# A change to a kernel

A Trainium2 kernel in raw Bass. Each change is traced through the code before it is run; then its result is given, and at the end why.

## The inputs

From the reference program:

~~~python
kernel_name = 'mk_gnn_resnorm_d1_gnn_r8_23a17b'
~~~

The reference program's inputs, by name, type and shape:

~~~text
x: float32 [12500, 160]
src: int32 [400000]
dst: int32 [400000]
edge_attr_4: float32 [400000, 4]
edge_attr_64: float32 [400000, 64]
node_vec1: float32 [12500, 1]
L0_gnn_lin1_ws: float32 [64, 64]
L0_gnn_lin1_wv: float32 [32, 32]
L0_gnn_fc_w1: float32 [64, 64]
L0_gnn_fc_w2: float32 [64, 224]
L0_gnn_sc_ws: float32 [64, 96]
L0_gnn_sc_wv: float32 [32, 32]
L0_gnn_lin2_ws: float32 [96, 96]
L0_gnn_lin2_wv: float32 [128, 32]
~~~

## The kernel

This version passes the check below. Parts that the changes do not touch are left out, as marked.

~~~python
from contextlib import ExitStack
import numpy as np
import concourse.bass as bass
from concourse import mybir
F32 = mybir.dt.float32
I32 = mybir.dt.int32
ALU = mybir.AluOpType
ACT = mybir.ActivationFunctionType
AX = mybir.AxisListType
ds = bass.ds
P = 128
N, E = 12500, 400000
S, V, HID = 64, 32, 64
F = S + 3 * V
SO = S + V
WN = 2 * S + 3 * V
PW = 14 * V
K4 = 4
AW = F
TW = AW - P
EPS = 1e-5
TILES = 3128
EP = TILES * P
QT = 4
QUADS = TILES // QT
W = 32
W8 = 8
CHECKS = 9
RING = 8
ROUNDS = QUADS // RING
# ... lines 31 to 36 stand in the diff
SRC_FIRST = 128
E4_FIRST = E4_ROUNDS * RING * QT
E4_PIECES = 8
E4_PIECE = (TILES - E4_FIRST) // E4_PIECES
assert E4_FIRST + E4_PIECES * E4_PIECE == TILES and REST % 2 == 0
NBLK = (N + P - 1) // P
REAL = -(-E // P)
LAST_REAL = REAL - (QUADS - 1) * QT
EARLY_QUAD = QUADS - 2
SPARE_FREE = QUADS - REST + 2
# ... lines 47 to 52 stand in the diff
B5X, B4Z, B2A, B5Y, B2B, B4X, B5Z, B4Y, B3X, B1A = 0, 1, 2, 3, 4, 5, 6, 8, 9, 12
PICK = [(B3X, 1), (B2A, 1), (B5X, 2), (B5X, 1)]
LOW_AT = V * PICK[1][0]
LOW_STEP = V * (PICK[0][0] - PICK[1][0])
HIGH = V * (PICK[2][0] + 5 * PICK[2][1] - 1)
# ... lines 58 to 63 stand in the diff
def lin2_rows():
    rows = []
    for k in range(K4):
        first, step = PICK[k]
        for j in range(5):
            block, a = first + step * j, k - 1
            if block in (B1A, B1A + 1):
                rows.append((block - B1A, None, C_S))
            elif block in (B4X, B4Y, B4Z):
                assert (B4X, B4Y, B4Z)[a] == block
                rows.append((2, None, C_S * 3 ** -0.5))
            elif block in (B2A, B2B):
                rows.append((int(block == B2B), a, C_V))
            elif block in range(B3X, B3X + 3):
                rows.append((2, block - B3X, C_V))
            else:
                c = (B5X, B5Y, B5Z).index(block)
                i = 3 - a - c
                rows.append((3, i, C_V * 2 ** -0.5 * (1 if (c - i) % 3 == 1 else -1)))
    return rows
class Shared:
    pass
def picked(prod, k):
    first, step = PICK[k]
# ... lines 88 to 94 left out
def setup_block(nc, io, m):
    with ExitStack() as ctx:
        def sb(name, shape, dt=F32):
# ... lines 98 to 107 stand in the diff
        iot = sb("iot", [P, P], I32)
        iotf = sb("iotf", [P, P])
        iotk = sb("iotk", [P, K4], I32)
        iotp = sb("iotp", [1, 2, P], I32)
        rowp = sb("rowp", [1, 2, P])
        place = sb("place", [P, 3])
        far = sb("far", [P, K4])
        dist = sb("dist", [P, W])
        iotw = sb("iotw", [P, W], I32)
        ones = sb("ones", [P, P])
        l1v = sb("l1v", [P, V])
        l2s = sb("l2s", [P, 3, SO])
        l2v = sb("l2v", [P, 4, V])
        scv = sb("scv", [3 * V, V])
        lw1 = sb("lw1", [P, P])
        lw1z = sb("lw1z", [P, 2 * V])
# ... lines 124 to 146 stand in the diff
        s_row = sem("place_rows_ready")
        s_place = sem("places_ready")
# ... lines 149 to 161 stand in the diff
            r = slice(V * i, V * i + V)
            loads += [(l2s[r, :, :], io["lin2_ws"].rearrange("(q r) d -> r q d", r=V)),
                      (l2v[r, :, :], io["lin2_wv"].rearrange("(q r) d -> r q d", r=V))]
        for i in range(3):
            loads.append((scv[V * i:V * i + V, :], io["sc_wv"]))
        late = []
        for half in range(2):
            r = slice(S * half, S * half + S)
            at = 0
            for src, width in W_ORDER:
# ... lines 172 to 205 stand in the diff
            nc.gpsimd.iota(iot[:], pattern=[[1, P]], base=0, channel_multiplier=-1).then_inc(s_iota, 1)
            nc.gpsimd.iota(iotp[:, 0, :], pattern=[[0, P // W8], [1, W8]], base=0, channel_multiplier=0).then_inc(s_iota, 1)
            nc.gpsimd.iota(iotp[:, 1, :], pattern=[[0, K4], [1, K4], [0, W8]], base=0, channel_multiplier=0).then_inc(s_iota, 1)
            nc.gpsimd.iota(iotk[:], pattern=[[1, K4]], base=0, channel_multiplier=0).then_inc(s_iota, 1)
            nc.gpsimd.iota(iotw[:], pattern=[[1, W]], base=0, channel_multiplier=0).then_inc(s_iota, 1)
            nc.gpsimd.iota(iotr[:], pattern=[[P, ROUNDS - 1]], base=P, channel_multiplier=0).then_inc(s_iota, 1)
# ... lines 212 to 221 stand in the diff
            def then(ins):
                ins.then_inc(s_dve, 1)
                step[0] += 1
                dve.wait_ge(s_dve, step[0])
# ... lines 226 to 234 left out
            for i in range(K4):
                r = slice(V * i, V * i + V)
# ... lines 237 to 316 stand in the diff
            def keep_warm(columns):
                nc.tensor.matmul(psf[:, 0:columns], ones[:], wide[:, 0:columns], start=True, stop=True)
# ... lines 319 to 384 stand in the diff
            return ctx.enter_context(nc.sbuf_tensor(name, shape, dt))
        def sem(name):
            return ctx.enter_context(nc.semaphore(name))
# ... lines 388 to 395 stand in the diff
        aggsb = sb("aggsb", [P, 2, AW])
        ag = sb("nag", [P, K4 * AW])
# ... lines 398 to 408 left out
        before = sb("before", [P, P])
# ... lines 410 to 414 left out
        psw = [ctx.enter_context(nc.psum_tensor(f"psw{b}", [P, QT, 256], F32)) for b in range(2)]
        psx = ctx.enter_context(nc.psum_tensor("psx", [P, 2 * CH], F32))
        pst = ctx.enter_context(nc.psum_tensor("pst_e", [P, 512], F32))
        psd = ctx.enter_context(nc.psum_tensor("psd", [P, 512], F32))
        psg = ctx.enter_context(nc.psum_tensor("psg", [P, 512], F32))
        win = psd[:, 0:W8]
        shift = psd[:, W8:W8 + P]
# ... lines 422 to 430 left out
        stores_seen = sem("stores_seen")
        rows_loaded = [sem(f"rows_loaded{u}") for u in range(RING)]
# ... lines 433 to 508 left out
        late = psum_bufs(input_bufs(Shared(), ag[:], xin[:], turned[:]), psx[:], psx[:, 0:P], psx[:, 0:2 * SO])
# ... lines 510 to 521 left out
        def _(sp):
# ... lines 523 to 571 left out
            with sp.Else():
# ... lines 573 to 589 left out
                sp.wait_ge(g_added, 16 * TILES)
# ... lines 591 to 596 left out
                node_store(NBLK - 1, LASTN, main)
                sp.wait_ge(n_out, 16 * NBLK)
# ... lines 599 to 604 stand in the diff
                    pool.wait_ge(tiles_summed, summed)
                t = q * QT + j
                if t == SRC_FIRST:
                    pool.wait_ge(src_loaded, 16)
# ... lines 609 to 618 stand in the diff
                    pool.sem_inc(g_seen, 1)
                    nc.gpsimd.indirect_dma_start(
                        out=rows[:, 0, :], out_offset=None, in_=m.h,
                        in_offset=bass.IndirectOffsetOnAxis(ap=idx[:, 0:1], axis=0)).then_inc(g_rows, 16)
                    pool.wait_ge(g_copy, t + 1)
                    pool.sem_inc(g_seen, 1)
                    nc.gpsimd.indirect_dma_start(
                        out=m.agg, out_offset=bass.IndirectOffsetOnAxis(ap=row[:, 0:1], axis=0),
                        in_=gsum[:], in_offset=None, compute_op=ALU.add).then_inc(g_added, 16)
        @block.scalar
        def _(act):
            miss = act.value_load(m.misses[0:1, 0:1], min_val=0, max_val=CHECKS * P)
# ... lines 631 to 636 stand in the diff
                act.wait_ge(hid_summed, r + 1)
                if free:
                    act.wait_ge(w_ready, 2 * r)
                nc.scalar.activation(hid[:], psx[:], ACT.Silu, scale=HID ** -0.5).then_inc(hid_ready, 1)
                if following:
                    load(r + 1)
            def copy_out(q, i, b, free):
# ... lines 644 to 646 left out
                for k in range(K4):
                    r = slice(W * k, W * k + W)
                    ins = nc.scalar.activation(aggsb[r, b, :], joined(psg[r, :], k), ACT.Copy)
# ... lines 650 to 653 left out
            def store(q, i, b, u, free):
                at = act.snap(bases[u], min_val=0, max_val=N - 1)
                act.wait_ge(agg_copied, q + 1)
                act.sem_inc(stores_seen, 1)
                if b:
                    act.wait_ge(agg_stored[0], 16 * (i + 1))
                elif free:
                    act.wait_ge(agg_stored[1], 16 * i)
                act.sem_inc(stores_seen, 1)
                act.dma_start(m.agg[ds(at, W), :].rearrange("n (k c) -> k n c", k=K4),
                              aggsb[:, b, :]).then_inc(agg_stored[b], 16)
# ... lines 665 to 749 left out
        def _(dve):
            miss = dve.value_load(m.misses[0:1, 0:1], min_val=0, max_val=CHECKS * P)
            def window_hits(I, u):
                tiles = ds((I * RING + u) * QT, 2 * QT)
# ... lines 754 to 760 stand in the diff
                    dve.wait_ge(tiles_summed, q - PRING + 1)
                if b == 0:
                    window_hits(I, u)
                if b == 0:
                    dve.wait_ge(hot_ready, RING // 2 * I + u // 2 + 1)
                nc.vector.tensor_tensor(
                    sel[:, q % PRING, :, :, :], hot[:, u // 2 % 2, QT * b:QT * b + QT, :].unsqueeze(2).to_broadcast([P, QT, K4, W8]),
                    m.e4[:, ds(q * QT, QT), :].unsqueeze(3).to_broadcast([P, QT, K4, W8]), ALU.mult)
                if tiles < QT:
# ... lines 770 to 776 stand in the diff
                    dve.wait_ge(quad_summed, q - PRING + 1)
                nc.vector.tensor_tensor(
                    shifts[:, q % PRING, :, :, :].rearrange("p h k n -> p h (k n)"),
                    shift.unsqueeze(1).to_broadcast([P, 2, P]),
                    m.off[:, ds(q, 1), :].rearrange("p o h -> p (o h)").unsqueeze(2).to_broadcast([P, 2, P]),
                    ALU.is_equal).then_inc(shifts_ready, 1)
            def node_residual(k, width, bufs, following):
# ... lines 784 to 788 left out
                nc.vector.tensor_scalar(bufs.gate[r, :], bufs.tanh_g[r, :], 0.5, 0.5, ALU.mult, ALU.add).then_inc(n_gate, 1)
# ... lines 790 to 806 left out
            def node_normalise(k, width, bufs, stored):
# ... lines 808 to 811 left out
                dve.sem_inc(n_tick, 1)
                nc.vector.reciprocal(bufs.rstd[r, :], bufs.rstd[r, :]).then_inc(n_rstd, 1)
                dve.wait_ge(n_rstd, k + 1)
                nc.vector.tensor_scalar(bufs.yn[r, :], bufs.y[r, :], bufs.aggr[r, 0:1], bufs.rstd[r, :], ALU.subtract, ALU.mult).then_inc(n_norm, 1)
# ... lines 816 to 820 left out
            def node_all(k, width, stored):
                node_finish(k, width, main, stored)
# ... lines 823 to 829 stand in the diff
                        node_stats(R - 3, P, main)
                    if finishing and u == 4:
# ... lines 832 to 836 left out
            with dve.If(miss == 0):
                nc.vector.tensor_copy(win, m.win[:, 0:W8])
                nc.vector.tensor_copy(shift, m.shift[:].rearrange("p k n -> p (k n)")).then_inc(kept, 1)
# ... lines 840 to 865 left out
                    def then(ins):
                        ins.then_inc(g_step, 1)
                        step[0] += 1
                        dve.wait_ge(g_step, t * STEPS + step[0])
# ... lines 870 to 940 left out
            def keep_warm(times):
                for n in range(times):
                    nc.tensor.matmul(pst[:, 0:256], m.ident[:], tsum[:, 0, 0:256], start=True, stop=True)
# ... lines 944 to 1010 left out
def build(nc, io):
    with ExitStack() as ctx:
        def sb(name, shape, dt=F32):
            return ctx.enter_context(nc.sbuf_tensor(name, shape, dt))
# ... lines 1015 to 1017 left out
        m.src = sb("src_cols", [P, TILES], I32)
        m.dst = sb("dst_cols", [P, TILES], I32)
        m.local = sb("dst_in_window", [P, TILES])
        m.e4 = sb("e4_cols", [P, TILES, K4])
        m.base = sb("window_base", [1, QUADS], I32)
        m.off = sb("tile_offset", [P, QUADS, 2])
        m.misses = sb("misses", [1, 1], I32)
        m.a = sb("a_cols", [P, NBLK])
        m.ahalf = sb("a_half", [P, NBLK])
        m.ident = sb("ident", [P, P])
        m.earlier = sb("earlier", [P, P])
        m.win = sb("win", [P, W])
        m.shift = sb("shift", [P, K4, W])
        m.spare = sb("spare", [P, 1], I32)
        m.fc1 = sb("fc1", [P, P])
        m.fc2 = sb("fc2", [P, 2 * 256])
        m.mscs = sb("mscs", [S, SO])
        m.mscv = sb("mscv", [3 * V, 3 * V])
# ... lines 1036 to 1041 stand in the diff
           L0_gnn_fc_w2, L0_gnn_sc_ws, L0_gnn_sc_wv, L0_gnn_lin2_ws, L0_gnn_lin2_wv):
    import concourse.bacc as bacc
    from concourse.bass_utils import run_bass_kernel_spmd
    x, src, dst = np.asarray(x), np.asarray(src), np.asarray(dst)
    e4, es = np.asarray(edge_attr_4), np.asarray(edge_attr_64)
    def padded(x, row):
        return np.concatenate([x, np.repeat(row, EP - E, axis=0)])
    src, dst = padded(src, src[-1:]), padded(dst, dst[-1:])
    e4, es = padded(e4, np.zeros_like(e4[:1])), padded(es, np.zeros_like(es[:1]))
    xT = np.concatenate([x[:, :S].T, x[:, S:].reshape(N, V, 3).transpose(2, 1, 0).reshape(3 * V, N)])
    chunks = -(-NBLK // CB)
    whole = N // (CB * P) * (CB * P)
    def strided(x):
        rows = x.shape[0]
        return np.concatenate([x[:, :whole].reshape(rows, whole // (CB * P), P, CB).transpose(0, 1, 3, 2).reshape(rows, whole), x[:, whole:]], axis=1)
    xq = strided(xT)
    a = np.concatenate([np.asarray(node_vec1).reshape(1, N), np.zeros((1, NBLK * P - N), xT.dtype)], axis=1)
    xz = np.concatenate([xq[P:F], np.zeros((V, chunks * CB * P - N), xT.dtype)], axis=1)
    xp = np.concatenate([xT, np.zeros((F, NBLK * P - N), xT.dtype)], axis=1).reshape(F, NBLK, P).transpose(1, 0, 2)
# ... lines 1061 to 1067 stand in the diff
        "e4T": e4.reshape(TILES, P, K4).transpose(1, 0, 2),
        "esP": es.reshape(QUADS, 2, 2, P, S).transpose(2, 4, 0, 1, 3).reshape(2 * S, QUADS * CH),
# ... lines 1070 to 1074 left out
    io, launch = {}, {}
    for name, a in arrays.items():
        a = np.ascontiguousarray(a)
        launch[f"in_{name}"] = a
        io[name] = nc.dram_tensor(f"in_{name}", a.shape, mybir.dt.from_np(a.dtype), kind="ExternalInput").ap()
# ... lines 1080 to 1082 left out
~~~

## The check

Each version is built for the chip and then run in the instruction-level simulator with its race detector on. The run must end, and the outputs must be finite and agree with the reference within bounds. A version can fail by a data race, a semaphore race, a deadlock, NaN or inf, wrong values, a read of memory that it has not written, or a refusal by the build. The simulator fills memory that was never written with NaN and refuses most reads of bytes that still belong to an earlier tile.

## Change 1, to the kernel above

~~~diff
--- before.py
+++ after.py
@@ -31,6 +31,7 @@
 REST = QUADS - ROUNDS * RING
 GROUP = 2
 PRING = 4
+LOOSE = 6 * RING
 QE = QT * P
 CH = QE // 2
 E4_ROUNDS = 4
@@ -47,6 +48,7 @@
 assert 0 < LAST_REAL <= QT and REST == 6 and ROUNDS == NBLK - 1
 LASTN = N - (NBLK - 1) * P
 CB = 4
+SLOTS = 8
 AGG_ROWS = 99 * P
 SPARE = N + W
 W_ORDER = [(64, 64), (192, 32), (160, 32), (128, 32), (0, 64)]
@@ -58,6 +60,16 @@
 assert LOW_STEP >= AW and HIGH >= V * (PICK[3][0] + 5 * PICK[3][1])
 CHUNKS = K4 * F // P
 CHUNKED = NBLK // CB * CB
+XW = F + 1
+HCHUNKS = NBLK // CB
+AHEAD = RING
+XBEFORE = [6, 9, 11, 14, 16, 19, 21, 24]
+UNITS = [unit for c in range(HCHUNKS + 1) for unit in [("h", c)] + [("x", j) for j in range(AHEAD) if XBEFORE[j] == c]]
+assert len(XBEFORE) == AHEAD and len(UNITS) == HCHUNKS + 1 + AHEAD and AHEAD * QT <= SRC_FIRST
+def unit_of(kind, c):
+    return UNITS.index((kind, c))
+def second_halves(n):
+    return sum(unit != ("h", HCHUNKS) for unit in UNITS[0:n])
 C_W = HID ** -0.5 * 16.0 ** -0.5
 C_S = C_W * SO ** -0.5
 C_V = C_W * P ** -0.5
@@ -98,10 +110,17 @@
             return ctx.enter_context(nc.sbuf_tensor(name, shape, dt))
         def sem(name):
             return ctx.enter_context(nc.semaphore(name))
-        SLOTS = 8
-        xa = sb("xa", [P, SLOTS, CB * P])
-        xz = sb("xz", [P, SLOTS, P])
-        hrow = sb("hrow", [P, SLOTS, CB, F])
+        later = m.e4[:, E4_FIRST:TILES, :].rearrange("p t k -> p (t k)")
+        at_xz, at_hrow = SLOTS * CB * P, SLOTS * CB * P + SLOTS * P
+        assert at_hrow + SLOTS * CB * F <= (TILES - E4_FIRST) * K4
+        xa = later[:, 0:at_xz].rearrange("p (s n) -> p s n", s=SLOTS)
+        xz = later[:, at_xz:at_hrow].rearrange("p (s n) -> p s n", s=SLOTS)
+        hrow = later[:, at_hrow:at_hrow + SLOTS * CB * F].rearrange("p (s b f) -> p s b f", s=SLOTS, f=F)
+        flat = m.prod[:].rearrange("p r t w -> p (r t w)")
+        xg = flat[:, 0:AHEAD * QT * XW].rearrange("p (t f) -> p t f", f=XW)
+        xt = sb("x_turned", [P, CB * P])
+        xzt = sb("x_last_turned", [P, P])
+        xlast = sb("x_last", [P, P])
         a_rows = sb("a_rows", [P, CHUNKED])
         wide = sb("wide", [P, 512])
         warm = sb("warm", [P, 1])
@@ -124,23 +143,29 @@
         stage_s = sb("stage_s", [S, S])
         stage_sc = sb("stage_sc", [S, SO])
         tbase = sb("tbase", [P, TILES], I32)
+        qbase = sb("qbase", [P, QUADS], I32)
         delta = sb("delta", [P, QUADS - 1])
-        after = sb("after", [P, TILES - QT])
+        after = sb("after", [P, QUADS - 2])
         ext = sb("ext", [P, 8])
         iotr = sb("iotr", [P, ROUNDS - 1], I32)
         fence = sb("fence", [P, ROUNDS - 1])
         bad = sb("bad", [P, CHECKS])
         badn = sb("badn", [1, 1])
         psh = [ctx.enter_context(nc.psum_tensor(f"psh{i}", [P, 2, 512], F32)) for i in range(2)]
-        psp = ctx.enter_context(nc.psum_tensor("psp", [P, 512], F32))
         psf = ctx.enter_context(nc.psum_tensor("psf", [P, 512], F32))
+        pxt = ctx.enter_context(nc.psum_tensor("pxt", [P, 512], F32))
+        pxz = ctx.enter_context(nc.psum_tensor("pxz", [P, 512], F32))
+        psp = pxz[:, P:P + 2]
         s_lin1 = sem("lin1_loaded")
         s_w = sem("weights_loaded")
+        s_fcw = sem("fc_loaded")
         s_dst = sem("dst_loaded")
         s_edge = sem("edge_columns_loaded")
+        s_src = sem("first_sources_loaded")
         s_iota = sem("iotas_made")
         s_dve = sem("vector_steps")
         s_ones = sem("ones_made")
+        s_ident = sem("ident_made")
         s_fc = sem("fc_cleared")
         s_lw = sem("lin1_scaled")
         s_a = sem("node_vec_loaded")
@@ -149,13 +174,19 @@
         s_bad = sem("misses_marked")
         s_badn = sem("misses_counted")
         s_xin = [sem(f"x_loaded{c}") for c in range(SLOTS)]
-        s_hps = sem("h_in_psum")
-        s_tick = sem("scalar_ticks")
-        s_hcp = sem("h_copied")
-        s_hout = [sem(f"h_stored{c}") for c in range(SLOTS)]
-        chunks = NBLK // CB
-        rounds = chunks // SLOTS
-        rest = N - chunks * CB * P
+        s_xrow = [sem(f"x_rows_loaded{j}") for j in range(AHEAD)]
+        s_xlast = sem("x_last_joined")
+        s_xps = sem("x_turned_in_psum")
+        s_xcp = sem("x_turned_copied")
+        s_xzcp = sem("x_last_copied")
+        s_low = sem("low_half_in_psum")
+        s_high = sem("high_half_in_psum")
+        s_lowcp = sem("low_half_copied")
+        s_highcp = sem("high_half_copied")
+        s_tick = sem("setup_ticks")
+        s_hout = m.h_stored
+        rest = N - HCHUNKS * CB * P
+        done = CB * HCHUNKS
         block = ctx.enter_context(nc.Block())
         loads = [(stage_sc[:], io["sc_ws"])]
         for i in range(K4):
@@ -172,34 +203,37 @@
                 late.append((m.fc2[r, 256 * half + at:256 * half + at + width], io["fc_w2"][:, src:src + width]))
                 at += width
             late.append((m.fc1[r, r], io["fc_w1"]))
-        n_w = 16 * (len(loads) + len(late))
+        n_w, n_fcw = 16 * len(loads), 16 * len(late)
         @block.sync
         def _(sp):
             sp.dma_start(stage_s[:], io["lin1_ws"]).then_inc(s_lin1, 16)
             for i in range(K4):
                 sp.dma_start(l1v[V * i:V * i + V, :], io["lin1_wv"]).then_inc(s_lin1, 16)
-            def load_x(c, chunk, width):
-                sp.dma_start(xa[:, c, 0:width], io["xaT"][:, ds(chunk * (CB * P), width)]).then_inc(s_xin[c], 16)
-                sp.dma_start(xz[:, c, :], io["xzT"][:, ds(chunk * P, P)]).then_inc(s_xin[c], 16)
-            load_x(0, 0, CB * P)
+            def load_x(c, width):
+                if c >= SLOTS:
+                    sp.wait_ge(s_high, second_halves(unit_of("h", c - SLOTS)) + 1)
+                    sp.sem_inc(s_tick, 1)
+                sp.dma_start(xa[:, c % SLOTS, 0:width], io["xaT"][:, c * CB * P:c * CB * P + width]).then_inc(s_xin[c % SLOTS], 16)
+                sp.dma_start(xz[:, c % SLOTS, :], io["xzT"][:, c * P:c * P + P]).then_inc(s_xin[c % SLOTS], 16)
+            load_x(0, CB * P)
             sp.dma_start(a_rows[:], io["aP"]).then_inc(s_a, 16)
             sp.dma_start(m.a[:], io["aT"]).then_inc(s_a, 16)
-            for c in range(1, SLOTS):
-                load_x(c, c, CB * P)
+            for c in range(1, 4):
+                load_x(c, CB * P)
             sp.dma_start(m.dst[:], io["dstT"]).then_inc(s_dst, 16)
             sp.dma_start(tbase[:], io["tile_base"].to_broadcast([P, TILES])).then_inc(s_dst, 16)
-            with sp.Fori(1, rounds) as i:
-                for c in range(SLOTS):
-                    sp.wait_ge(s_hps, CB * (SLOTS * (i - 1) + c + 1))
-                    sp.sem_inc(s_tick, 1)
-                    load_x(c, SLOTS * i + c, CB * P)
-            sp.wait_ge(s_hps, CB * (chunks - SLOTS + 1))
-            load_x(0, chunks, rest)
+            for j in range(QT):
+                sp.dma_start(qbase[W * j:W * j + W, :], io["quad_base"][j:j + 1, :].to_broadcast([W, QUADS])).then_inc(s_dst, 16)
+            for c in range(4, HCHUNKS):
+                load_x(c, CB * P)
+            load_x(HCHUNKS, rest)
             sp.dma_start(m.e4[:, 0:E4_FIRST, :], io["e4T"][:, 0:E4_FIRST, :]).then_inc(s_edge, 16)
-            sp.dma_start(m.src[:, 0:SRC_FIRST], io["srcT"][:, 0:SRC_FIRST]).then_inc(s_edge, 16)
-            for c in range(SLOTS):
-                sp.wait_ge(s_hout[c], 16 * (rounds + (2 if c == 0 else 0)))
-            sp.wait_ge(s_edge, 32)
+            sp.wait_ge(s_fc, 1)
+            sp.sem_inc(s_tick, 1)
+            for dst, src in late:
+                sp.dma_start(dst, src).then_inc(s_fcw, 16)
+            sp.wait_ge(s_edge, 16)
+            sp.wait_ge(s_fcw, n_fcw)
             sp.wait_ge(m.es_loaded, 16)
         @block.gpsimd
         def _(pool):
@@ -212,10 +246,11 @@
             nc.gpsimd.iota(m.spare[:], pattern=[[1, 1]], base=SPARE, channel_multiplier=1).then_inc(s_iota, 1)
             for dst, src in loads:
                 pool.dma_start(dst, src).then_inc(s_w, 16)
-            pool.wait_ge(s_fc, 1)
-            for dst, src in late:
-                pool.dma_start(dst, src).then_inc(s_w, 16)
-            pool.wait_ge(s_w, n_w)
+            pool.wait_ge(s_src, 16)
+            for t in range(AHEAD * QT):
+                nc.gpsimd.indirect_dma_start(
+                    out=xg[:, t, :], out_offset=None, in_=io["xg"],
+                    in_offset=bass.IndirectOffsetOnAxis(ap=m.src[:, t:t + 1], axis=0)).then_inc(s_xrow[t // QT], 16)
         @block.vector
         def _(dve):
             step = [0]
@@ -237,80 +272,145 @@
                 c = slice(V * (i % 2), V * (i % 2) + V)
                 last = nc.vector.tensor_scalar(lw1z[r, c], l1v[r, :], V ** -0.5, None, ALU.mult)
             last.then_inc(s_lw, 1)
-            nc.vector.memset(m.fc2[:], 0.0)
-            nc.vector.memset(m.fc1[:], 0.0).then_inc(s_fc, 1)
-            dve.wait_ge(s_iota, 7)
-            then(nc.vector.tensor_copy(iotf[:], iot[:]))
-            then(nc.vector.tensor_scalar(m.ident[:], iotf[:], 0.0, None, ALU.is_equal))
-            nc.vector.tensor_scalar(m.earlier[:], iotf[:], 0.0, None, ALU.is_lt)
-            nc.vector.tensor_copy(m.win[:], iotw[:])
-            nc.vector.memset(m.w5[:], 0.0)
-            then(nc.vector.memset(m.mscv[:], 0.0))
-            nc.vector.tensor_copy(rowp[:], iotp[:]).then_inc(s_row, 1)
-            dve.wait_ge(s_place, 1)
-            then(nc.vector.tensor_copy(place[:, 0:2], psp[:, 0:2]))
-            nc.vector.tensor_scalar(dist[:], m.win[:], place[:, 0:1], None, ALU.subtract)
-            then(nc.vector.tensor_copy(far[:], iotk[:]))
-            then(nc.vector.tensor_scalar(far[:], far[:], place[:, 1:2], 1e6, ALU.not_equal, ALU.mult))
-            then(nc.vector.tensor_tensor(m.shift[:], dist[:].unsqueeze(1).to_broadcast([P, K4, W]),
-                                         far[:].unsqueeze(2).to_broadcast([P, K4, W]), ALU.add))
-            dve.wait_ge(s_a, 32)
-            nc.vector.tensor_scalar(m.ahalf[:], m.a[:], 0.5, None, ALU.mult)
-            dve.wait_ge(s_w, n_w)
-            nc.vector.tensor_scalar(m.mscs[:], stage_sc[:], S ** -0.5, None, ALU.mult)
+            def high_half(n, kind, c):
+                if kind == "h" and c >= SLOTS:
+                    dve.wait_ge(s_hout[c % SLOTS], 16 * (c // SLOTS))
+                    dve.sem_inc(s_tick, 1)
+                dve.wait_ge(s_high, second_halves(n) + 1)
+                if kind == "h":
+                    out, scale = hrow[:, c % SLOTS, 2:CB, :], a_rows[:, CB * c + 2:CB * c + CB].unsqueeze(2)
+                else:
+                    out, scale = m.rows[:, QT * c + 2:QT * c + QT, :], xg[:, QT * c + 2:QT * c + QT, F:XW]
+                nc.vector.tensor_tensor(out, psh[n % 2][:, 1, 0:2 * F].rearrange("p (b f) -> p b f", f=F),
+                                        scale.to_broadcast([P, 2, F]), ALU.mult).then_inc(s_highcp, 1)
+            def identity():
+                dve.wait_ge(s_iota, 7)
+                then(nc.vector.tensor_copy(iotf[:], iot[:]))
+                nc.vector.tensor_scalar(m.ident[:], iotf[:], 0.0, None, ALU.is_equal).then_inc(s_ident, 1)
+                nc.vector.tensor_scalar(m.earlier[:], iotf[:], 0.0, None, ALU.is_lt)
+                nc.vector.tensor_copy(m.win[:], iotw[:])
+                nc.vector.tensor_copy(rowp[:], iotp[:]).then_inc(s_row, 1)
+            def clear():
+                nc.vector.memset(m.fc2[:], 0.0)
+                nc.vector.memset(m.fc1[:], 0.0).then_inc(s_fc, 1)
+                nc.vector.memset(m.w5[:], 0.0)
+                then(nc.vector.memset(m.mscv[:], 0.0))
+            def shift_pattern():
+                dve.wait_ge(s_place, 1)
+                then(nc.vector.tensor_copy(place[:, 0:2], psp))
+                nc.vector.tensor_scalar(dist[:], m.win[:], place[:, 0:1], None, ALU.subtract)
+                then(nc.vector.tensor_copy(far[:], iotk[:]))
+                then(nc.vector.tensor_scalar(far[:], far[:], place[:, 1:2], 1e6, ALU.not_equal, ALU.mult))
+                then(nc.vector.tensor_tensor(m.shift[:], dist[:].unsqueeze(1).to_broadcast([P, K4, W]),
+                                             far[:].unsqueeze(2).to_broadcast([P, K4, W]), ALU.add))
+                nc.vector.tensor_scalar(m.ahalf[:], m.a[:], 0.5, None, ALU.mult)
             def axis(t, r, i):
                 return t[r, :].rearrange("p (d i) -> p d i", i=3)[:, :, i]
-            for i in range(3):
-                r = slice(V * i, V * i + V)
-                nc.vector.tensor_scalar(axis(m.mscv, r, i), scv[r, :], V ** -0.5, None, ALU.mult)
-            for n, (part, to, scale) in enumerate(lin2_rows()):
-                r, chunk = slice(V * (n % 4), V * (n % 4) + V), m.w5[:, n // 4, :]
-                if to is None:
-                    last = nc.vector.tensor_scalar(chunk[r, 0:SO], l2s[r, part, :], scale, None, ALU.mult)
-                else:
-                    last = nc.vector.tensor_scalar(axis(chunk[:, SO:2 * SO], r, to), l2v[r, part, :], scale, None, ALU.mult)
-            then(last)
-            dve.wait_ge(s_dst, 32)
-            nc.vector.tensor_copy(m.base[:], m.dst[0:1, 0:TILES:QT])
-            nc.vector.tensor_tensor(m.local[:], m.dst[:], tbase[:], ALU.subtract)
-            for j in range(QT):
-                r = slice(W * j, W * j + W)
-                nc.vector.tensor_tensor(m.off[r, :, 0], tbase[r, j:TILES:QT], tbase[r, 0:TILES:QT], ALU.subtract)
-                nc.vector.tensor_tensor(m.off[r, 1:QUADS, 1], tbase[r, j:TILES - QT:QT], tbase[r, QT:TILES:QT], ALU.subtract)
-            nc.vector.memset(m.off[:, 0:1, 1], -1e6)
-            nc.vector.tensor_tensor(delta[:], tbase[:, QT:TILES:QT], tbase[:, 0:TILES - QT:QT], ALU.subtract)
-            nc.vector.tensor_tensor(fence[:], tbase[:, (2 * RING + 1) * QT:TILES:RING * QT], iotr[:], ALU.subtract)
-            then(nc.vector.tensor_tensor(
-                after[:].rearrange("p (q t) -> p q t", t=QT), m.dst[:, 0:TILES - QT].rearrange("p (q t) -> p q t", t=QT),
-                tbase[:, QT:TILES:QT].unsqueeze(2).to_broadcast([P, QUADS - 1, QT]), ALU.subtract))
-            nc.vector.tensor_reduce(ext[:, 0:1], m.local[:], AX.X, ALU.max)
-            nc.vector.tensor_reduce(ext[:, 1:2], m.local[:], AX.X, ALU.min)
-            nc.vector.tensor_reduce(ext[:, 2:3], m.off[:, :, 0], AX.X, ALU.max)
-            nc.vector.tensor_reduce(ext[:, 3:4], m.off[:, :, 0], AX.X, ALU.min)
-            nc.vector.tensor_reduce(ext[:, 4:5], delta[:], AX.X, ALU.max)
-            nc.vector.tensor_reduce(ext[:, 5:6], delta[:], AX.X, ALU.min)
-            nc.vector.tensor_reduce(ext[:, 7:8], fence[:], AX.X, ALU.min)
-            then(nc.vector.tensor_reduce(ext[:, 6:7], after[:], AX.X, ALU.max))
+            def self_weights():
+                dve.wait_ge(s_w, n_w)
+                nc.vector.tensor_scalar(m.mscs[:], stage_sc[:], S ** -0.5, None, ALU.mult)
+                for i in range(3):
+                    r = slice(V * i, V * i + V)
+                    nc.vector.tensor_scalar(axis(m.mscv, r, i), scv[r, :], V ** -0.5, None, ALU.mult)
+            def lin2_weights(k):
+                for n, (part, to, scale) in enumerate(lin2_rows()):
+                    if n // 5 != k:
+                        continue
+                    r, chunk = slice(V * (n % 4), V * (n % 4) + V), m.w5[:, n // 4, :]
+                    if to is None:
+                        nc.vector.tensor_scalar(chunk[r, 0:SO], l2s[r, part, :], scale, None, ALU.mult)
+                    else:
+                        nc.vector.tensor_scalar(axis(chunk[:, SO:2 * SO], r, to), l2v[r, part, :], scale, None, ALU.mult)
+            def local_nodes(half):
+                tiles = slice(TILES // 2 * half, TILES // 2 * half + TILES // 2)
+                return nc.vector.tensor_tensor(m.local[:, tiles], m.dst[:, tiles], tbase[:, tiles], ALU.subtract)
+            def window_starts():
+                nc.vector.tensor_copy(m.base[:], m.dst[0:1, 0:TILES:QT])
+                nc.vector.tensor_tensor(m.off[:, :, 0], qbase[:], tbase[:, 0:TILES:QT], ALU.subtract)
+            def window_steps():
+                nc.vector.tensor_tensor(m.off[:, 1:QUADS, 1], qbase[:, 0:QUADS - 1], tbase[:, QT:TILES:QT], ALU.subtract)
+                nc.vector.memset(m.off[:, 0:1, 1], -1e6)
+                nc.vector.tensor_tensor(delta[:], tbase[:, QT:TILES:QT], tbase[:, 0:TILES - QT:QT], ALU.subtract)
+            def reach():
+                nc.vector.tensor_tensor(fence[:], tbase[:, (2 * RING + 1) * QT:TILES:RING * QT], iotr[:], ALU.subtract)
+                then(nc.vector.tensor_tensor(after[:], qbase[:, 0:QUADS - 2], tbase[:, 2 * QT:TILES:QT], ALU.subtract))
+            def extreme(n, of, op):
+                return nc.vector.tensor_reduce(ext[:, n:n + 1], of, AX.X, op)
             def check(n, value, limit, op):
                 return nc.vector.tensor_scalar(bad[:, n:n + 1], value, float(limit), None, op)
-            check(0, ext[:, 0:1], W8 - 1, ALU.is_gt)
-            check(1, ext[:, 1:2], 0, ALU.is_lt)
-            check(2, ext[:, 2:3], W - W8, ALU.is_gt)
-            check(3, ext[:, 3:4], 0, ALU.is_lt)
-            check(4, ext[:, 4:5], W, ALU.is_gt)
-            check(5, ext[:, 5:6], 1, ALU.is_lt)
-            check(6, ext[:, 6:7], 0, ALU.is_gt)
-            check(8, ext[:, 7:8], 0, ALU.is_lt)
-            nc.vector.tensor_copy(place[:, 0:1], tbase[:, 0:1])
-            nc.vector.tensor_copy(place[:, 2:3], tbase[:, EARLY_QUAD * QT:EARLY_QUAD * QT + 1])
-            then(nc.vector.tensor_copy(place[:, 1:2], tbase[:, TILES - QT:TILES - QT + 1]))
-            nc.vector.tensor_scalar(place[:, 0:1], place[:, 0:1], 0.0, None, ALU.is_gt)
-            nc.vector.tensor_scalar(place[:, 2:3], place[:, 2:3], float((NBLK - 1) * P), None, ALU.is_lt)
-            then(nc.vector.tensor_scalar(place[:, 1:2], place[:, 1:2], float(N - W), None, ALU.is_lt))
-            nc.vector.tensor_reduce(bad[:, 7:8], place[:], AX.X, ALU.max).then_inc(s_bad, 1)
-            dve.wait_ge(s_badn, 1)
-            then(nc.vector.tensor_reduce(badn[:], psf[0:1, 0:CHECKS], AX.X, ALU.add))
-            then(nc.vector.tensor_copy(m.misses[:], badn[:]))
+            def checks():
+                check(0, ext[:, 0:1], W8 - 1, ALU.is_gt)
+                check(1, ext[:, 1:2], 0, ALU.is_lt)
+                check(2, ext[:, 2:3], W - W8, ALU.is_gt)
+                check(3, ext[:, 3:4], 0, ALU.is_lt)
+                check(4, ext[:, 4:5], W, ALU.is_gt)
+                check(5, ext[:, 5:6], 1, ALU.is_lt)
+                check(6, ext[:, 6:7], -W8, ALU.is_gt)
+                check(8, ext[:, 7:8], 0, ALU.is_lt)
+                nc.vector.tensor_copy(place[:, 0:1], tbase[:, 0:1])
+                nc.vector.tensor_copy(place[:, 2:3], tbase[:, EARLY_QUAD * QT:EARLY_QUAD * QT + 1])
+                then(nc.vector.tensor_copy(place[:, 1:2], tbase[:, TILES - QT:TILES - QT + 1]))
+                nc.vector.tensor_scalar(place[:, 0:1], place[:, 0:1], 0.0, None, ALU.is_gt)
+                nc.vector.tensor_scalar(place[:, 2:3], place[:, 2:3], float((NBLK - 1) * P), None, ALU.is_lt)
+                then(nc.vector.tensor_scalar(place[:, 1:2], place[:, 1:2], float(N - W), None, ALU.is_lt))
+                nc.vector.tensor_reduce(bad[:, 7:8], place[:], AX.X, ALU.max).then_inc(s_bad, 1)
+            def count_misses():
+                dve.wait_ge(s_badn, 1)
+                then(nc.vector.tensor_reduce(badn[:], psf[0:1, 0:CHECKS], AX.X, ALU.add))
+                then(nc.vector.tensor_copy(m.misses[:], badn[:]))
+            for n, (kind, c) in enumerate(UNITS):
+                if n == 1:
+                    identity()
+                if n == 2:
+                    clear()
+                if n == 4:
+                    dve.wait_ge(s_a, 32)
+                    shift_pattern()
+                if n == 6:
+                    dve.wait_ge(s_dst, 32 + 16 * QT)
+                    then(local_nodes(0))
+                if n == 7:
+                    then(local_nodes(1))
+                if n == 8:
+                    window_starts()
+                if n == 9:
+                    window_steps()
+                if n == 10:
+                    reach()
+                if n == 11:
+                    extreme(0, m.local[:], ALU.max)
+                if n == 12:
+                    self_weights()
+                if 13 <= n < 17:
+                    lin2_weights(n - 13)
+                if n == 17:
+                    extreme(1, m.local[:], ALU.min)
+                if n == 18:
+                    extreme(2, m.off[:, :, 0], ALU.max)
+                if n == 19:
+                    extreme(3, m.off[:, :, 0], ALU.min)
+                if n == 20:
+                    extreme(4, delta[:], ALU.max)
+                if n == 21:
+                    extreme(5, delta[:], ALU.min)
+                if n == 22:
+                    extreme(7, fence[:], ALU.min)
+                    then(extreme(6, after[:], ALU.max))
+                if n == 23:
+                    checks()
+                if n == 26:
+                    count_misses()
+                if n + 1 < len(UNITS) and UNITS[n + 1][0] == "x":
+                    j = UNITS[n + 1][1]
+                    dve.wait_ge(s_xrow[j], 16 * QT)
+                    nc.vector.tensor_copy(xlast[:].rearrange("p (t c) -> p t c", c=V),
+                                          xg[:, QT * j:QT * j + QT, P:F]).then_inc(s_xlast, 1)
+                if kind == "x":
+                    dve.wait_ge(s_xps, c + 1)
+                    nc.vector.tensor_copy(xzt[:], pxz[:, 0:P]).then_inc(s_xzcp, 1)
+                if (kind, c) == ("h", HCHUNKS):
+                    continue
+                high_half(n, kind, c)
         @block.tensor
         def _(pe):
             pe.wait_ge(s_ones, 1)
@@ -319,66 +419,93 @@
             for n in range(6):
                 keep_warm(512)
             pe.wait_ge(s_lw, 1)
-            def out_of(c, b):
-                return psh[c % 2][:, b // 2, F * (b % 2):F * (b % 2) + F]
-            def chunk(c, i, widths, arrived, free):
-                keep_warm(256)
-                pe.wait_ge(s_xin[c], arrived)
-                for v in range(len(widths) // 2):
-                    if free:
-                        pe.wait_ge(s_hcp, CB * (SLOTS * i + c - 2) + 2 * v + 2)
-                    for b in (2 * v, 2 * v + 1):
-                        nc.tensor.matmul(out_of(c, b)[0:widths[b], 0:P], xa[:, c, b * P:b * P + widths[b]], lw1[:], start=True,
-                                         stop=True)
-                    r = slice(S * v, S * v + S)
-                    both = psh[c % 2][:, v, 0:2 * F].rearrange("p (b f) -> p b f", f=F)[:, :, P:F]
-                    nc.tensor.matmul(both, xz[r, c, :], lw1z[r, :], start=True, stop=True).then_inc(s_hps, 2)
-            for c in range(SLOTS):
-                chunk(c, 0, [P] * CB, 32, c >= 2)
-                if c == 0:
+            def half(n, v, widths, left, last):
+                for b in range(2):
+                    out = psh[n % 2][0:widths[b], v, F * b:F * b + P]
+                    nc.tensor.matmul(out, left[:, (2 * v + b) * P:(2 * v + b) * P + widths[b]], lw1[:], start=True, stop=True)
+                r = slice(S * v, S * v + S)
+                both = psh[n % 2][:, v, 0:2 * F].rearrange("p (b f) -> p b f", f=F)[:, :, P:F]
+                return nc.tensor.matmul(both, last[r, :], lw1z[r, :], start=True, stop=True)
+            def turn(j):
+                pe.wait_ge(s_xrow[j], 16 * QT)
+                for t in range(QT):
+                    nc.tensor.matmul(pxt[:, P * t:P * t + P], xg[:, QT * j + t, 0:P], m.ident[:], start=True, stop=True,
+                                     is_transpose=True, skip_group_check=True)
+                pe.wait_ge(s_xlast, j + 1)
+                nc.tensor.matmul(pxz[:, 0:P], xlast[:], m.ident[:], start=True, stop=True,
+                                 is_transpose=True, skip_group_check=True).then_inc(s_xps, 1)
+            for n, (kind, c) in enumerate(UNITS):
+                if n + 1 < len(UNITS) and UNITS[n + 1][0] == "x":
+                    if UNITS[n + 1][1] == 0:
+                        pe.wait_ge(s_ident, 1)
+                    turn(UNITS[n + 1][1])
+                if kind == "h":
+                    keep_warm(256)
+                    pe.wait_ge(s_xin[c % SLOTS], 32 * (c // SLOTS + 1))
+                    left, last = xa[:, c % SLOTS, :], xz[:, c % SLOTS, :]
+                else:
+                    pe.wait_ge(s_xcp, c + 1)
+                    pe.wait_ge(s_xzcp, c + 1)
+                    left, last = xt[:], xzt[:]
+                if n >= 2:
+                    pe.wait_ge(s_lowcp, n - 1)
+                if (kind, c) == ("h", HCHUNKS):
+                    half(n, 0, [P, LASTN], left, last).then_inc(s_low, 1)
+                else:
+                    half(n, 0, [P, P], left, last).then_inc(s_low, 1)
+                    if n >= 2:
+                        pe.wait_ge(s_highcp, second_halves(n - 1))
+                    half(n, 1, [P, P], left, last).then_inc(s_high, 1)
+                if n == 2:
                     pe.wait_ge(s_row, 1)
-                    for n in range(2):
-                        ins = nc.tensor.matmul(psp[:, n:n + 1], rowp[:, n, :], ones[0:1, 0:1], start=True, stop=True)
+                    for k in range(2):
+                        ins = nc.tensor.matmul(psp[:, k:k + 1], rowp[:, k, :], ones[0:1, 0:1], start=True, stop=True)
                     ins.then_inc(s_place, 1)
-            with pe.Fori(1, rounds) as i:
-                for c in range(SLOTS):
-                    chunk(c, i, [P] * CB, 32 * (i + 1), True)
-            chunk(0, rounds, [P, LASTN], 32 * rounds + 32, True)
-            pe.wait_ge(s_bad, 1)
-            nc.tensor.matmul(psf[0:1, 0:CHECKS], ones[:, 0:1], bad[:], start=True, stop=True).then_inc(s_badn, 1)
+                if n == 25:
+                    pe.wait_ge(s_bad, 1)
+                    nc.tensor.matmul(psf[0:1, 0:CHECKS], ones[:, 0:1], bad[:], start=True, stop=True).then_inc(s_badn, 1)
         @block.scalar
         def _(act):
+            act.dma_start(m.src[:, 0:SRC_FIRST], io["srcT"][:, 0:SRC_FIRST]).then_inc(s_src, 16)
             act.dma_start(m.es[:], io["esP"][:, 0:2 * CH]).then_inc(m.es_loaded, 16)
             act.wait_ge(s_ones, 1)
             nc.scalar.activation(warm[:], ones[:, 0:1], ACT.Silu)
             act.wait_ge(s_a, 32)
-            def chunk(c, i, first):
-                if not first:
-                    act.wait_ge(s_hout[c], 16 * i)
-                at = SLOTS * i + c
-                for b in range(CB):
-                    if b % 2 == 0:
-                        act.wait_ge(s_hps, CB * at + b + 2)
-                        act.sem_inc(s_tick, 1)
-                    nc.scalar.activation(hrow[:, c, b, :], psh[c % 2][:, b // 2, F * (b % 2):F * (b % 2) + F], ACT.Copy,
-                                         scale=a_rows[:, ds(at * CB + b, 1)]).then_inc(s_hcp, 1)
-                act.wait_ge(s_hcp, CB * (at + 1))
-                act.dma_start(m.h[ds(at * (CB * P), CB * P), :].rearrange("(p b) f -> p b f", b=CB),
-                              hrow[:, c, :, :]).then_inc(s_hout[c], 16)
-            for c in range(SLOTS):
-                chunk(c, 0, True)
-            with act.Fori(1, rounds) as i:
-                for c in range(SLOTS):
-                    chunk(c, i, False)
-            act.wait_ge(s_hout[0], 16 * rounds)
-            done = CB * chunks
-            for b, width in enumerate([P, LASTN]):
-                act.wait_ge(s_hps, done + 2)
-                nc.scalar.activation(hrow[0:width, 0, b, :], psh[0][0:width, 0, F * b:F * b + F], ACT.Copy,
-                                     scale=m.a[0:width, done + b:done + b + 1]).then_inc(s_hcp, 1)
-            act.wait_ge(s_hcp, done + 2)
-            act.dma_start(m.h[done * P:done * P + P, :], hrow[:, 0, 0, :]).then_inc(s_hout[0], 16)
-            act.dma_start(m.h[done * P + P:N, :], hrow[0:LASTN, 0, 1, :]).then_inc(s_hout[0], 16)
+            def low_half(n, kind, c):
+                if kind == "h" and c >= SLOTS:
+                    act.wait_ge(s_hout[c % SLOTS], 16 * (c // SLOTS))
+                    act.sem_inc(s_tick, 1)
+                act.wait_ge(s_low, n + 1)
+                for b in range(2):
+                    width = LASTN if (kind, c) == ("h", HCHUNKS) and b == 1 else P
+                    r = slice(0, width)
+                    if kind == "x":
+                        out, scale = m.rows[:, QT * c + b, :], xg[:, QT * c + b, F:XW]
+                    else:
+                        out = hrow[r, c % SLOTS, b, :]
+                        scale = a_rows[:, CB * c + b:CB * c + b + 1] if c < HCHUNKS else m.a[r, done + b:done + b + 1]
+                    ins = nc.scalar.activation(out, psh[n % 2][r, 0, F * b:F * b + F], ACT.Copy, scale=scale)
+                ins.then_inc(s_lowcp, 1)
+            def store(c):
+                n = unit_of("h", c)
+                act.wait_ge(s_lowcp, n + 1)
+                if c < HCHUNKS:
+                    act.sem_inc(s_tick, 1)
+                    act.wait_ge(s_highcp, second_halves(n) + 1)
+                    act.dma_start(m.h[c * (CB * P):(c + 1) * (CB * P), :].rearrange("(p b) f -> p b f", b=CB),
+                                  hrow[:, c % SLOTS, :, :]).then_inc(s_hout[c % SLOTS], 16)
+                else:
+                    act.dma_start(m.h[done * P:done * P + P, :], hrow[:, c % SLOTS, 0, :]).then_inc(s_hout[c % SLOTS], 16)
+                    act.dma_start(m.h[done * P + P:N, :], hrow[0:LASTN, c % SLOTS, 1, :]).then_inc(s_hout[c % SLOTS], 16)
+            for n, (kind, c) in enumerate(UNITS):
+                if kind == "x":
+                    act.wait_ge(s_xps, c + 1)
+                    nc.scalar.activation(xt[:], pxt[:], ACT.Copy).then_inc(s_xcp, 1)
+                low_half(n, kind, c)
+                if n and UNITS[n - 1][0] == "h":
+                    store(UNITS[n - 1][1])
+            if UNITS[-1][0] == "h":
+                store(UNITS[-1][1])
 def edge_block(nc, io, m):
     with ExitStack() as ctx:
         def sb(name, shape, dt=F32):
@@ -388,8 +515,7 @@
         es, es_loaded = m.es, m.es_loaded
         hid = sb("hid", [P, 2 * CH])
         idx = sb("idx", [P, 1], I32)
-        rows = sb("rows", [P, RING * QT, F])
-        prod = sb("prod", [P, PRING, QT, PW])
+        rows, prod = m.rows, m.prod
         sel = sb("sel", [P, PRING, QT, K4, W8])
         tsum = sb("tsum", [P, 2, 512])
         shifts = sb("shifts", [P, PRING, 2, K4, W])
@@ -599,6 +725,9 @@
         @block.gpsimd
         def _(pool):
             miss = pool.value_load(m.misses[0:1, 0:1], min_val=0, max_val=CHECKS * P)
+            for c in range(len(m.h_stored)):
+                pool.wait_ge(m.h_stored[c], m.h_stores[c])
+                pool.sem_inc(stores_seen, 1)
             def gather(q, j, summed):
                 u = q % RING
                 if summed:
@@ -609,10 +738,16 @@
                 nc.gpsimd.indirect_dma_start(
                     out=rows[:, u * QT + j, :], out_offset=None, in_=m.h,
                     in_offset=bass.IndirectOffsetOnAxis(ap=m.src[:, t:t + 1], axis=0)).then_inc(rows_loaded[u], 16)
+            def freed(q):
+                if q < 2 * RING:
+                    return q - RING + 1
+                if q % GROUP:
+                    return 0
+                return q - RING + GROUP if q < LOOSE else q - 2
             with pool.If(miss == 0):
-                for q in range(QUADS):
+                for q in range(AHEAD, QUADS):
                     for j in range(QT if q < QUADS - 1 else LAST_REAL):
-                        gather(q, j, max(0, q - 2) if j == 0 and q % GROUP == 0 and q >= GROUP else 0)
+                        gather(q, j, freed(q) if j == 0 else 0)
             with pool.Else():
                 with pool.Fori(0, TILES) as t:
                     pool.wait_ge(g_idx, t + 1)
@@ -631,6 +766,10 @@
             def load(r):
                 act.dma_start(es[:], io["esP"][:, ds(r * (2 * CH), 2 * CH)]).then_inc(es_loaded, 16)
             def load_edges(q):
+                if q == 0:
+                    for c in range(len(m.h_stored)):
+                        act.wait_ge(m.h_stored[c], m.h_stores[c])
+                        act.sem_inc(stores_seen, 1)
                 tiles = slice(E4_FIRST + q * E4_PIECE, E4_FIRST + (q + 1) * E4_PIECE)
                 act.dma_start(m.e4[:, tiles, :], io["e4T"][:, tiles, :]).then_inc(e4_loaded, 16)
             def activate(r, free, following):
@@ -754,7 +893,7 @@
                 nc.vector.tensor_tensor(
                     hot[:, u // 2 % 2, :, :], win.unsqueeze(1).to_broadcast([P, 2 * QT, W8]),
                     m.local[:, tiles].unsqueeze(2).to_broadcast([P, 2 * QT, W8]), ALU.is_equal).then_inc(hot_ready, 1)
-            def products(I, u, tiles=QT):
+            def products(I, u, loaded, tiles=QT):
                 q = I * RING + u
                 b = u % 2
                 if q >= PRING:
@@ -770,7 +909,8 @@
                     nc.vector.memset(rows[:, QT * u + tiles:QT * u + QT, :], 0.0).then_inc(pad_cleared, 1)
                     dve.wait_ge(pad_cleared, 1)
                 dve.wait_ge(w_ready, q + 1)
-                dve.wait_ge(rows_loaded[u], 16 * (QT * I + tiles))
+                if loaded:
+                    dve.wait_ge(rows_loaded[u], 16 * (QT * (I - 1) + tiles))
                 vec = rows[:, QT * u:QT * u + QT, :]
                 all_products(prod[:, q % PRING, :, :], psw[b], vec, QT).then_inc(prod_ready, 1)
                 if q >= PRING:
@@ -823,7 +963,7 @@
                 node_normalise(k, width, main, stored)
             def round_of(R, quads, first, finishing, stored):
                 for u in range(quads):
-                    products(R, u, LAST_REAL if quads < RING and u == quads - 1 else QT)
+                    products(R, u, not first, LAST_REAL if quads < RING and u == quads - 1 else QT)
                     if finishing and u == 2:
                         node_residual(R - 3, P, main, stored)
                     if finishing and u == 3:
@@ -1036,6 +1176,10 @@
         m.w5 = sb("w5", [P, CHUNKS, 2 * SO])
         m.es = sb("es", [P, 2 * CH])
         m.es_loaded = ctx.enter_context(nc.semaphore("es_loaded"))
+        m.rows = sb("rows", [P, RING * QT, F])
+        m.prod = sb("prod", [P, PRING, QT, PW])
+        m.h_stored = [ctx.enter_context(nc.semaphore(f"h_stored{c}")) for c in range(SLOTS)]
+        m.h_stores = [16 * (len(range(c, HCHUNKS, SLOTS)) + (2 if c == HCHUNKS % SLOTS else 0)) for c in range(SLOTS)]
         setup_block(nc, io, m)
         edge_block(nc, io, m)
 def kernel(x, src, dst, edge_attr_4, edge_attr_64, node_vec1, L0_gnn_lin1_ws, L0_gnn_lin1_wv, L0_gnn_fc_w1,
@@ -1061,7 +1205,10 @@
     xN = np.zeros((NBLK, P, F + 2 * P), xT.dtype)
     xN[:, :, 0:F] = np.concatenate([x, np.zeros((NBLK * P - N, F), x.dtype)]).reshape(NBLK, P, F)
     xN[:, 0:S, F:F + P], xN[:, 0:3 * V, F + P:] = xp[:, 0:S], xp[:, S:F]
+    tile_base = dst.reshape(TILES, P)[:, 0]
     arrays = {
+        "xg": np.concatenate([xT.T, np.asarray(node_vec1).reshape(N, 1)], axis=1),
+        "quad_base": tile_base.reshape(QUADS, QT).T,
         "xN": xN.reshape(NBLK * P, F + 2 * P), "xaT": xq[0:P], "aT": a.reshape(NBLK, P).T, "aP": strided(a[:, :whole]).reshape(CHUNKED, P).T, "xzT": xz.reshape(V, chunks, CB, P).transpose(2, 0, 1, 3).reshape(CB * V, chunks * P),
         "srcT": src.reshape(TILES, P).T, "dstT": dst.reshape(TILES, P).T, "dst": dst.reshape(TILES, P),
         "tile_base": dst.reshape(TILES, P)[:, 0:1].T,
~~~

### Trace

1. Hunks in order.
- Constants: `LOOSE`, `SLOTS`, `XW`, `HCHUNKS`, `XBEFORE`, `UNITS` and two index helpers.
- Setup buffers: `xa`, `xz`, `hrow` become views of `m.e4`, and `xg` a view of `m.prod`. `xt`, `xzt`, `xlast` and `qbase` are new, and `after` shrinks.
- PSUM: `psp` moves into `pxz`, and `pxt` and `pxz` are new. Many semaphores are new.
- Sync queue: unrolled loads, `quad_base`, and the late fc loads.
- Pool: 32 gathers from `io["xg"]`.
- Vector: the second half of each unit, with setup pieces spread between units.
- Tensor: `half`, `turn`, the place matmuls at n=2, the miss count at n=25.
- Scalar: the first halves and the stores.
- Edge block: `rows` and `prod` become persistent, `h_stored` is waited on there, and `freed`, `loaded` and `AHEAD` are new.
- Host: `xg` and `quad_base`.

2. Sizes. F=160, NBLK=98, HCHUNKS=24, `E4_FIRST`=128. The views need 4096+1024+5120=10240 floats, and (3128-128)*4=12000 exist. `xg` needs 32*161=5152 of the 7168 floats of `prod`. Setup gains 49152 bytes for `rows` and `prod` and loses 40960 for the three staging buffers. The small tensors change it by about -3 KiB, so net growth is about 5 KiB. The full total cannot be formed because some allocations are left out. PSUM in setup: `psh` 4 banks, `psf`, `pxt`, `pxz`, which is 7 of 8.

3. Units by hand. h0 to h6 are n=0..6, and x0 is 7. h7..h9 are 8..10, and x1 is 11. h10 and h11 are 12 and 13, and x2 is 14. h12..h14 are 15..17, and x3 is 18. h15 and h16 are 19 and 20, and x4 is 21. h17..h19 are 22..24, and x5 is 25. h20 and h21 are 26 and 27, and x6 is 28. h22..h24 are 29..31, and x7 is 32. No two x units are adjacent.

4. Can a half be overwritten before it is read? At n the tensor queue waits `s_lowcp` >= n-1, so the low half of n-2 has been copied. For the high half it waits `second_halves(n - 1)`; at n=2 that is 1, unit 0. At n=32 it is `second_halves(31)`=31, units 0..30, and h24 at 31 has no second half. Scalar reads only bank v=0 of `psh[n % 2]` and Vector only v=1, so the two engines never meet in a bank.

5. Do the turned copies hold their order? `turn(0)` runs at n=6 and waits `s_xrow[0]` >= 64. It writes `pxt`, then waits `s_xlast` >= 1 before `pxz`. Scalar copies `pxt` and Vector copies `pxz` after `s_xps` >= 1, and both `s_xcp` and `s_xzcp` gate unit 7. `turn(1)` runs at n=10, after those waits. `xlast` is rewritten only after Vector passed `s_xps` for the previous j. `xt` is rewritten only after a later `s_xps`; matmuls complete in program order, so the halves that read the old `xt` are done.

6. `psp` shares a bank with the `pxz` transposes. Vector reads it at its n=4, and the first transpose into `pxz` waits `s_xlast`, which Vector raises at its n=6. That wait closes the bank question.

7. Layout of an x unit: `xg` columns 0..127 transpose to features by nodes, as `xa` is. `xlast` as (t c) transposes to the 32-row blocks that `lw1z` expects. Column 160 is the node scale. `rows[:, QT*c+2:QT*c+4]` and the two Scalar rows fill all four, so 32 rows are written before the edge block.

8. Does the load ring lock? Chunk 8 waits `s_high` >= `second_halves(0)`+1 = 1, and `half(0, 1)` raises it. Chunk 24 waits for h16 at n=20, so 21. Nothing in those units needs the later chunk. `hrow` reuse at c=8 waits `s_hout[0]` >= 16 on both Vector and Scalar. The fc loads follow `s_fc`, raised at Vector n=2. No cycle appears.

9. The miss count is next, since its matmul moved from the end of the queue into the middle. At n=25 the tensor queue does
`pe.wait_ge(s_bad, 1)` and then `nc.tensor.matmul(psf[0:1, 0:CHECKS], ones[:, 0:1], bad[:], ...).then_inc(s_badn, 1)`.
Vector raises `s_bad` in `checks()` at its n=23, which precedes `high_half(23)`. The tensor queue at n=25 needs `s_highcp` >= `second_halves(24)`=24, so this does not block. Vector reads the count at its n=26: `dve.wait_ge(s_badn, 1)` and `nc.vector.tensor_reduce(badn[:], psf[0:1, 0:CHECKS], AX.X, ALU.add)`.

10. What does the tensor queue do after n=25? Is `psf` left alone until Vector has read it? Unit 26 is h20, kind "h". UNITS[27] is h21, so no `turn` comes first. The first statement is therefore `keep_warm(256)`, defined as `nc.tensor.matmul(psf[:, 0:columns], ones[:], wide[:, 0:columns], start=True, stop=True)`. It writes `psf[:, 0:256]`, which includes `psf[0:1, 0:9]`, directly behind the count matmul. No wait stands between them: `s_xin` and `s_lowcp` are waited on after it, and neither says anything about the Vector read.

11. Could an earlier wait order the read before that write? The read needs `s_badn`, which rises only when the count matmul completes, and the next tensor instruction is the overwrite. The last Vector count seen by then is `s_highcp` >= 24, units 0..23. A wait that covers Vector's n=26 first comes at n=28, `second_halves(27)`=27. So the warming matmuls of n=26 and n=27 are both unordered with the read. In the old code the count matmul came last, after every `chunk`, and no warming matmul followed it.

12. Consequence: a TensorE write and a VectorE read meet on one bank and quadrant with nothing ordering them. The Trainium skill's PSUM page says the hardware does not arbitrate such access and asks for semaphore guarding by bank and quadrant. The value is also lost: the overwrite can replace the nine counts with column sums of `wide`, and `m.misses` then chooses the edge path from them. The fill of `wide` is in left-out lines, so that value is not known.

13. Remaining places. Pool waits all eight `h_stored` before gathering from `m.h`. Scalar waits the same before `load_edges(0)` overwrites `hrow`. `h_stores[0]` is 16*(3+2)=80, matching h0, h8, h16 and the two stores of h24. `freed(8)`=1 covers quad 0; from 16 on, even quads wait q-6, which covers the odd one as well. `rows_loaded` in the second round waits 16*4. Whether left-out lines wait on `stores_seen` is not visible.

14. Weighing. Space, bank count, ring waits and turned copies hold on the printed lines. The `psf` overwrite has no ordering on any schedule, and it falls inside setup, before any output. Wrong values through `m.misses` would come later and depend on `wide`. The forecast is a data race on `psf` between `keep_warm(256)` of unit 26 and Vector's count reduction.

Verdict before the run: it fails with a data race (chance of passing: 5 in 100).

### Result

The version failed with a data race.

~~~text
RaceCondition: Single-core race (core 0)
READ(a_rows) without proper synchronization with prior op WRITE(a_rows) that updates node_vec_loaded to 16, but this READ only waited on node_vec_loaded >= 0. The prior op is SDMA packets on HWDGE queue of SP (qSPDynamicHW) engines 0,1,2,3,4,5,6,7,8,9,10,11,12,13,14,15 (#7 on engine 0).
Prior Instruction I-59 :  SP DMACopy out=[dt.float32@a_rows_set:[[96, 128], [1, 96]]] in=[dt.float32@in_aP_set:[[96, 128], [1, 96]]] queue=qSPDynamicHW mode=Copy oob_is_err=True cce_op=AluOpType.bypass single_packet=False ant_dge_precooked=True  update:S[node_vec_loaded]+=16
Current Instruction I-301 : DVE TensorTensor wait:S[high_half_in_psum]>=1 out=[dt.float32@e4_cols_set+5952:[[12512, 128], [1, 320]]] in=[dt.float32@psh0_set+512:[[1024, 128], [1, 320]], dt.float32@a_rows_set+2:[[96, 128], [1, 2], [0, 160]]] op=AluOpType.mult  update:S[high_half_copied]++1
~~~

## Trying a fix

The message names the Vector multiply `high_half_in_psum>=1`. That is `high_half(0, "h", 0)`, whose second operand, `a_rows[:, 2:4]`, appears as `a_rows_set+2`. SP loads `a_rows` and raises `s_a` by 16. Vector has not waited on `s_a` by then: `dve.wait_ge(s_a, 32)` stands under `if n == 4`, behind the multiplies of units 0 to 3. `s_high` comes from matmuls that read only `xa` and `xz`. The change set this off by moving the `a_rows` scaling of the second halves onto Vector. A repair needs the full 32 before unit 0, since both loads share `s_a`; Scalar already waits there. Steps 9 to 12 found a separate slip: `keep_warm(256)` may overwrite the counts in `psf`. They need a place that no matmul rewrites before Vector reads it.

~~~diff
--- before.py
+++ after.py
@@ -157,4 +157,5 @@
         pxz = ctx.enter_context(nc.psum_tensor("pxz", [P, 512], F32))
         psp = pxz[:, P:P + 2]
+        psm = pxz[0:1, P + 2:P + 2 + CHECKS]
         s_lin1 = sem("lin1_loaded")
         s_w = sem("weights_loaded")
@@ -357,5 +358,5 @@
             def count_misses():
                 dve.wait_ge(s_badn, 1)
-                then(nc.vector.tensor_reduce(badn[:], psf[0:1, 0:CHECKS], AX.X, ALU.add))
+                then(nc.vector.tensor_reduce(badn[:], psm, AX.X, ALU.add))
                 then(nc.vector.tensor_copy(m.misses[:], badn[:]))
             for n, (kind, c) in enumerate(UNITS):
@@ -364,6 +365,7 @@
                 if n == 2:
                     clear()
+                if n == 0:
+                    dve.wait_ge(s_a, 32)
                 if n == 4:
-                    dve.wait_ge(s_a, 32)
                     shift_pattern()
                 if n == 6:
@@ -464,5 +466,5 @@
                 if n == 25:
                     pe.wait_ge(s_bad, 1)
-                    nc.tensor.matmul(psf[0:1, 0:CHECKS], ones[:, 0:1], bad[:], start=True, stop=True).then_inc(s_badn, 1)
+                    nc.tensor.matmul(psm, ones[:, 0:1], bad[:], start=True, stop=True).then_inc(s_badn, 1)
         @block.scalar
         def _(act):
~~~

Vector holds both `s_a` loads before its first `a_rows` read, and those loads wait for no Vector work. The count matmul at n=25 follows the `s_xzcp` wait for x5. The next write to `pxz` waits for `s_xlast` 7, raised at Vector's n=27 after the count is read at n=26. No bank or buffer is added. The main risk is another fault hidden behind the first, in the x units or in left-out edge lines. Chance of passing: 66 in 100.

The patched version passed the check.

The run confirms the two moves together; it tested neither alone, and the patched version was not run on a chip. The patch cures the fault. It also makes Vector's first multiply wait for the load of `m.a`, which that multiply does not read; a separate semaphore for `a_rows` would spare that wait. The try's "read only `xa` and `xz`" is false: those matmuls also read `lw1` and `lw1z`, though still not `a_rows`.

## Why change 1 failed

The deciding rule is the one on the Trainium skill's DMA page: data has landed only when the semaphore's full increment has been waited for. Before the change Scalar did all the scaling, behind its own `act.wait_ge(s_a, 32)`. From n=2 that wait still reaches Vector, through `s_lowcp` and the tensor queue, but unit 0 lacked ordering. A chip would be exposed too, since nothing holds Vector until `a_rows` arrives, and stale scales could enter `m.h`.

The trace in hindsight. The outcome was reached by a wrong cause: steps 9 to 12 blame `psf`, while the message names `a_rows`. No step asked who orders the new Vector read of `a_rows`.

Step 11 is false: "A wait that covers Vector's n=26 first comes at n=28" and "n=26 and n=27 are both unordered". `turn(6)` at tensor n=27 waits `s_xlast` >= 7, raised at Vector n=27 after `count_misses()`; only n=26 is unordered. Its sentence "The last Vector count seen by then is `s_highcp` >= 24, units 0..23" is false too: at n=25 the tensor queue has also waited `s_xzcp` >= 6, which Vector raises at its n=25, though that is still ahead of the read at n=26.

Step 13 is false: "from 16 on, even quads wait q-6" holds for 16 to 46; from `LOOSE` = 48 the wait is q-2. Its "before `load_edges(0)` overwrites `hrow`" is false too: that call writes 375 tiles, the first 1500 floats of the view, which lie in `xa`, while `hrow` starts at float 5120.

Step 14 forecast the right kind of failure but named a pair other than the one that stopped the run.

The `psf` pair at n=26 is a genuine second fault by the code, which no message named; the patched version lacks it, having moved the count to `psm`, a slice of `pxz`. `stores_seen` rested on left-out lines.

To carry over. When work moves from one engine to another, list every operand the new engine reads and find, before its first trip, a wait on that operand's load on the new engine's own queue or carried through another semaphore it waits on. A wait the old engine performs does not by itself cover the new one.
